# A change to a kernel

A Trainium2 kernel in raw Bass. Each change is traced through the code before it is run; then its result is given, and at the end why.

## The inputs

From the reference program:

~~~python
kernel_name = 'mk_decoder_postln_d1_seqx_r8_0e14db'
~~~

The reference program's inputs, by name, type and shape:

~~~text
x: float32 [32, 56, 128]
ctx_1024: float32 [32, 1500, 128]
L0_attn_w_attn: float32 [128, 384]
L0_attn_b_attn: float32 [384]
L0_attn_w_proj: float32 [128, 128]
L0_attn_b_proj: float32 [128]
L0_xattn_wq: float32 [128, 128]
L0_xattn_wk: float32 [128, 128]
L0_xattn_wv: float32 [128, 128]
L0_xattn_wo: float32 [128, 128]
L0_xattn_rel_bias: float32 [32, 16]
L0_ffn_w1_w: float32 [512, 128]
L0_ffn_w1_s: float32 [512]
L0_ffn_w2_w: float32 [512, 128]
L0_ffn_w2_s: float32 [512]
L0_ffn_h1_w: float32 [512, 512]
L0_ffn_h1_s: float32 [512]
L0_ffn_h2_w: float32 [512, 512]
L0_ffn_h2_s: float32 [512]
L0_ffn_w3_w: float32 [128, 512]
L0_ffn_w3_s: float32 [128]
~~~

## The kernel

This version passes the check below. Parts that the changes do not touch are left out, as marked.

~~~python
from contextlib import ExitStack
import numpy as np
import concourse.bass as bass
from concourse import mybir
F32 = mybir.dt.float32
BF16 = mybir.dt.bfloat16
ALU = mybir.AluOpType
ACT = mybir.ActivationFunctionType
AX = mybir.AxisListType
B, T, C, S = 32, 56, 128, 1500
H, DH = 16, 8
HID = 512
P = 128
EPS = 1e-5
TOK = B * T
GB = 8
NG = B // GB
GT = GB * T
TT = 2 * T
NTG = GT // TT
PAIRS = H // 2
SLOTS = 6
KPART = (0, 1, 2, 0, 1, 0)
QPART = (0, 0, 0, 1, 1, 2)
STEP = SLOTS + 1
LANES = 2 * DH
M_ROW = STEP * LANES - 1
AUG = M_ROW + 3
HT = H * T
HALF = HT // 2
ST = -(-S // P)
CH = 500
NCH = S // CH
BOUND = (0, S - 2 * 512, S - 512, S)
FIRST_CH = BOUND[1]
RING = 3
SA_K = 2
SPARE = 2
Q_LOAD = 16 * SLOTS
BODY = 6
HEAD_START = 8
NEAR = 146
URANGE = NEAR + T - 1
VG = 6
A_COLS, B_COLS = 3 * T, 2 * T
PIECES = 5
E_RING = 4
ST_BANKS, MAX_BANKS = 3, 3
MASKED = -10000000000.0
LOWEST = -3.0e38
TWO_ONES = float(np.array([0x3F803F80], np.uint32).view(np.float32)[0])
def st_rows(j):
    return min(P, S - j * P)
class Shared:
    pass
def stack_rows(slot, first=0, lanes=LANES):
    return slice(STEP * first + slot, STEP * (first + lanes - 1) + slot + 1, STEP)
def stack_k(sp, d, m, u, signal, part=None):
    r = u % RING
    for slot, i in enumerate(KPART):
        if part is not None and i != part:
            continue
        sp.dma_start(m.kst[stack_rows(slot), r, :, :],
                     m.kparts[r, i, :, :].rearrange("(l p) s -> l p s", p=PAIRS)).then_inc(signal, 16)
def stack_q(sp, d, m, n, u, signal, slots=range(SLOTS)):
    for slot in slots:
        i = QPART[slot]
        sp.dma_start(m.qst[stack_rows(slot), u % RING, :, :].rearrange("l p c -> l (p c)"),
                     m.qparts[i, bass.ds(n, 1), :, :].rearrange("n l c -> (n l) c")).then_inc(signal, 16)
def store_q(sp, m, g):
    for i in range(3):
        for a in range(2):
            half = m.qparts[i, g * GB:(g + 1) * GB, DH * a:DH * (a + 1), :]
            sp.dma_start(half.rearrange("n l (p c) -> (l p) n c", c=TT)[:, :, a * T:(a + 1) * T],
                         m.qpart[a * C // 2:(a + 1) * C // 2, i, g * GT:(g + 1) * GT].rearrange(
                             "c (n t) -> c n t", t=T)).then_inc(m.s_qd[g], 16)
def max_scores(nc, m, dst, r, c, p):
    lo, hi = BOUND[c], BOUND[c + 1]
    return nc.tensor.matmul(dst[0:TT, 0:hi - lo], m.qst[0:M_ROW, r, p, :], m.kst[0:M_ROW, r, p, lo:hi],
                            start=True, stop=True)
def reduce_scores(nc, m, src, r, c, p):
    if c == 0:
        return nc.vector.tensor_tensor_reduce(
            out=m.near_out[:, p % MAX_BANKS, :], in0=src[0:TT, 0:FIRST_CH], in1=m.near_nat[:, p, :],
            scale=1.0, scalar=LOWEST, op0=ALU.add, op1=ALU.max, accum_out=m.cmax[:, r, 0, p:p + 1])
    return nc.vector.tensor_reduce(m.cmax[:, r, c, p:p + 1], src[0:TT, 0:BOUND[c + 1] - BOUND[c]], AX.X, ALU.max)
def self_attention_block(nc, d, m):
    with ExitStack() as ctx:
        sem = lambda n: ctx.enter_context(nc.semaphore("sa_" + n))
        sb = lambda n, sh, dt=F32: ctx.enter_context(nc.sbuf_tensor(n, sh, dt))
# ... lines 91 to 110 left out
        ps = ctx.enter_context(nc.psum_tensor("sa_ps", [P, 8, 512], F32))
# ... lines 112 to 122 left out
        K_AT, K_BANK = {1: 0, 5: 1}, (6, 2)
        NEAR_AT = {7: 0, 8: 1}
        def schedule(stages):
            number = {"pt": 2, "x1": 4, 6: 5}
            for tau in range(NG + 5):
                yield tau, "start"
                for st in stages:
                    if 0 <= tau - number.get(st, st) < NG:
                        yield tau - number.get(st, st), st
        NIN, NLD = 16 * 4, 16 * 5
        @block.sync
        def _(sp):
# ... lines 135 to 145 left out
            def clear_q(g):
                zeros = m.qst[:, :, :, :].rearrange("k r p c -> k (r p c)").rearrange("k (i z) -> k i z", i=3)
                sp.dma_start(m.qparts[:, g * GB:(g + 1) * GB, :, :].rearrange("i n l c -> (n l) i c"),
                             zeros).then_inc(s_qz[g], 16)
# ... lines 150 to 157 left out
            def store_k(n):
                sp.wait_ge(s_kr, 3 * n + 3)
                for i in range(3):
                    sp.dma_start(m.kparts[n, i, :, :], kpart[:, i, :]).then_inc(s_kw, 16)
# ... lines 162 to 184 left out
            for g in range(2, NG):
                sp.wait_ge(s_qz[g], 16)
        @block.gpsimd
        def _(pool):
            nc.gpsimd.memset(m.qst[:, :, :, :].bitcast(F32), 0.0).then_inc(s_mem, 1)
            nc.gpsimd.memset(eps[:, :], EPS).then_inc(s_xb, 1)
            nc.gpsimd.memset(m.near_nat[:, :, NEAR:FIRST_CH], 0.0).then_inc(s_mem, 1)
            nc.gpsimd.memset(m.kst[:, 1, :, :].bitcast(F32), TWO_ONES).then_inc(s_mem, 1)
            nc.gpsimd.memset(m.vals[:, :, :, :], 1.0).then_inc(s_mem, 1)
            pool.wait_ge(s_kf, 3)
            nc.gpsimd.tensor_tensor(kpart[:, 1, :], k_left, kpart[:, 0, :], ALU.subtract).then_inc(s_kr, 1)
            pool.wait_ge(s_kr, 1)
            nc.gpsimd.tensor_tensor(k_left, k_left, kpart[:, 0, :], ALU.subtract).then_inc(s_kr, 1)
            pool.wait_ge(s_kr, 2)
            nc.gpsimd.tensor_tensor(kpart[:, 2, :], k_left, kpart[:, 1, :], ALU.subtract).then_inc(s_kr, 1)
            pool.wait_ge(s_ld, NLD)
            pool.wait_ge(s_xn, 16)
            nc.gpsimd.tensor_tensor(m.x1[:, :, :], m.x1[:, :, :],
                                    bproj[:, :].unsqueeze(1).broadcast_to([TT, NG * NTG, C]),
                                    ALU.add).then_inc(s_xb, 1)
# ... lines 205 to 352 left out
        def _(dve):
            count = [0]
            def link(ins):
                count[0] += 1
                ins.then_inc(s_ch, 1)
                dve.wait_ge(s_ch, count[0])
# ... lines 359 to 362 left out
            for g, st in schedule((2, 1, 4, 0, "x1", 6)):
# ... lines 364 to 373 left out
                if st == 1:
                    dve.wait_ge(s_s, g + 1)
                    nc.vector.scalar_tensor_tensor(
                        out=scg, in0=ps[0:T, 4, 0:GT].rearrange("p (b s) -> p b s", b=GB), scalar=float(C) ** -0.5,
                        in1=mask[:, :].unsqueeze(1).broadcast_to([T, GB, T]), op0=ALU.mult, op1=ALU.add).then_inc(s_sm, 1)
                    dve.wait_ge(s_sm, g + 1)
                    link(nc.vector.tensor_reduce(smx[:, g, :], scg, AX.X, ALU.max))
                    nc.vector.tensor_tensor(scg, scg, bc(smx), ALU.subtract).then_inc(s_sub, 1)
                if st == 2:
                    dve.wait_ge(s_e, g + 1)
                    link(nc.vector.tensor_reduce(ssum[:, g, :], scg, AX.X, ALU.add))
                    link(nc.vector.reciprocal(srec[:, g, :], ssum[:, g, :]))
                    nc.vector.tensor_tensor(scg, scg, bc(srec), ALU.mult).then_inc(s_p, 1)
                    if g == NG - 1:
                        dve.wait_ge(s_kf, 6)
# ... lines 389 to 406 left out
                if st == "x1":
                    dve.wait_ge(s_sd, g + 1)
                    link(nc.vector.reciprocal(rstd[:, g, :], sd[:, g, :]))
                    for i in range(NTG):
                        ins = nc.vector.tensor_scalar(m.x1[:, g * NTG + i, :], res[:, g, i, :], mv[:, g, i, 0:1],
                                                      rstd[:, g, i:i + 1], ALU.subtract, ALU.mult)
                    ins.then_inc(s_x1, 1)
                if st == 6:
                    q = lambda i: qpart[:, i, g * GT:(g + 1) * GT]
                    dve.wait_ge(s_q1, g + 1)
                    nc.vector.tensor_tensor(qrest[:, g, :], ps[:, 0, 0:GT], q(0), ALU.subtract).then_inc(s_qr, 1)
                    dve.wait_ge(s_qr, g + 1)
                    link(nc.vector.tensor_copy(q(1), qrest[:, g, :]))
                    nc.vector.tensor_tensor(q(2), qrest[:, g, :], q(1), ALU.subtract).then_inc(s_q3, 1)
def cross_attention_block(nc, d, m):
    with ExitStack() as ctx:
        sem = lambda n: ctx.enter_context(nc.semaphore("ca_" + n))
        sb = lambda n, sh, dt=F32: ctx.enter_context(nc.sbuf_tensor(n, sh, dt))
        wk, wv, sel, ctxt = m.wk, m.wv, m.sel, m.ctxt
        k_left, kpart = sb("k_left", [C, S]), sb("kpart", [C, 3, S], BF16)
        e_sb = sb("e_sb", [P, E_RING, HT])
        nm3, nmp, ident_b = sb("nm3", [TT, 3, PAIRS], BF16), sb("nmp", [3 * PAIRS, TT], BF16), sb("ident_b", [TT, TT], BF16)
        x_sb, den, rec = sb("x_sb", [P, PIECES * T]), sb("den", [P, PIECES * T]), sb("rec", [P, PIECES * T])
        own, x_own = sb("own", [P, PIECES]), sb("x_own", [P, PIECES * T])
        max_ps = ctx.enter_context(nc.psum_tensor("max_ps", [P, MAX_BANKS, 512], F32))
        st_ps = ctx.enter_context(nc.psum_tensor("st_ps", [P, ST_BANKS, 512], F32))
        pv_ps = ctx.enter_context(nc.psum_tensor("pv_ps", [P, 512], F32))
        misc = ctx.enter_context(nc.psum_tensor("misc", [P, 512], F32))
        nm_ps = pv_ps[:, 512 - 2 * PAIRS:512].rearrange("q (i p) -> q i p", i=2)
        s_own = sem("own")
        s_ctx = m.s_ctx
        s_kw, s_q = [sem(f"kw{i}") for i in range(3)], [sem(f"q{r}") for r in range(RING)]
        s_md = [sem(f"md{r}") for r in range(2)]
        s_mx, s_mr = m.s_mx, m.s_mr
        s_st, s_kp, s_vp, s_nt, s_pv, s_dn = (sem(n) for n in ("st", "kp", "vp", "nt", "pv", "dn"))
        s_kf, s_ve, s_ex, s_xr, s_nr, s_dr = (sem(n) for n in ("kf", "ve", "ex", "xr", "nr", "dr"))
        s_kr, s_k3, s_ro, s_n0, s_n1, s_n2, s_ib = (sem(n) for n in ("kr", "k3", "ro", "n0", "n1", "n2", "ib"))
        s_nb, s_nm, s_rc, s_xo, s_xh, s_kz = (sem(n) for n in ("nb", "nm", "rc", "xo", "xh", "kz"))
        block = ctx.enter_context(nc.Block())
        def batch(g, u):
            return BODY * g + u
        def run(iteration):
            def whole(eng):
                for b in range(FIRST, B + 1):
                    iteration(0, b)
            return whole
        def filled(g, n, ring, step):
            return BODY // ring * step * g + step * (n // ring + 1)
        def later(g, n):
            return SA_K <= n < B
        def wait(eng, s, v):
            if not isinstance(v, int) or v > 0:
                eng.wait_ge(s, v)
        def live(g, n):
            return not isinstance(g, int) or 0 <= n < B
        FIRST = -2
        M0 = ST - HEAD_START // 2
        CHUNKS = PAIRS * NCH
        PAIRED = ST // 2
        NMT = M0 + 1
        HEAD_MISC = {1: ("v", 0, 1), 2: ("v", 1, 1), 3: ("v", 2, 1), NMT: ("nmt", 0, 1),
                     4: ("k", 0, 3), 5: ("k", 1, 3), 7: ("k", 2, 3)}
        MISC = {0: ("v", 0, 1), 1: ("v", 1, 1), 2: ("v", 2, 1), 3: ("den", 0, -1),
                4: ("k", 0, 3), 5: ("k", 1, 3), 7: ("k", 2, 3), NMT: ("nmt", 0, 1)}
        NM, REC_A, REC_B, XH = M0 - 1, 4, 5, 7
        def max_items(g, u, j):
            for i in range(2):
                lag, n = (1, 2 * (j + ST - M0) + i) if j < M0 else (2, 2 * (j - M0) + i)
                if live(g, u + lag):
                    yield lag, n, n // PAIRS, n % PAIRS
        def misc_user(g, u, j):
            user = (HEAD_MISC if u < 0 else MISC).get(j)
            return user if user and (later if user[0] == "k" else live)(g, u + user[2]) else None
        def misc_free(pe, g, u, j):
            for back in range(1, 4 * ST):
                uu, jj = u + (j - back) // ST, (j - back) % ST
                user = misc_user(g, uu, jj)
                if user:
                    kind, part, lag = user
                    n = batch(g, uu + lag)
                    if kind == "k":
                        pe.wait_ge(s_kf, 3 * (n - SA_K) + part + 1)
                    elif kind == "v":
                        pe.wait_ge(s_ve, 3 * n + part + 1)
                    else:
                        pe.wait_ge(s_dr if kind == "den" else s_nr, n + 1)
                    return
        @block.tensor
        def _(pe):
            def scores(g, u, j):
                if j == 0:
                    pe.wait_ge(s_md[u % 2], filled(g, u, 2, 16))
                K = st_rows(j)
                for h in range(2):
                    w = 2 * (batch(g, u) * ST + j) + h
                    wait(pe, s_ex, w - ST_BANKS + 1)
                    for p in range(4):
                        mm = nc.tensor.matmul(st_ps[0:K, w % ST_BANKS, p * TT:(p + 1) * TT],
                                              m.kst[0:AUG, u % RING, 4 * h + p, j * P:j * P + K],
                                              m.qst[0:AUG, u % RING, 4 * h + p, :],
                                              start=True, stop=True)
                    mm.then_inc(s_st, 1)
            def max_chunk(g, u, item):
                lag, n, c, p = item
                r = (u + lag) % RING
                if n == 0:
                    if later(g, u + lag):
                        pe.wait_ge(s_q[r], filled(g, u + lag - SA_K, RING, Q_LOAD))
                    else:
                        pe.wait_ge(m.s_ql[r], Q_LOAD)
                    pe.wait_ge(m.s_kl[r], filled(g, u + lag, RING, 96))
                wait(pe, s_mr, batch(g, u + lag) * CHUNKS + n - MAX_BANKS + 1)
                max_scores(nc, m, max_ps[:, n % MAX_BANKS, :], r, c, p).then_inc(s_mx, 1)
            def value_pair(g, u, t):
                n = batch(g, u)
                wait(pe, s_ex, 2 * (n * ST + t + 2))
                if t == 0:
                    wait(pe, s_xr, n)
                    wait(pe, s_ve, 3 * n + 3)
                for j in (t, t + 1):
                    K = st_rows(j)
                    for q in range(4):
                        nc.tensor.matmul(pv_ps[32 * q:32 * q + 32, 0:A_COLS],
                                         m.vals[0:K, u % 2, j, 32 * q:32 * q + 32],
                                         e_sb[0:K, j % E_RING, q * A_COLS:(q + 1) * A_COLS],
                                         start=(j == 0), stop=(j == ST - 1), skip_group_check=True)
                for j in (t, t + 1):
                    K = st_rows(j)
                    for i in range(2):
                        q = i + 2 * (j % 2)
                        off = 4 * A_COLS + i * B_COLS
                        mm = nc.tensor.matmul(pv_ps[32 * q:32 * q + 32, A_COLS:A_COLS + B_COLS],
                                              m.vals[0:K, u % 2, j, 32 * (4 + i):32 * (5 + i)],
                                              e_sb[0:K, j % E_RING, off:off + B_COLS],
                                              start=False, stop=(j >= ST - 2), skip_group_check=True)
                mm.then_inc(s_pv, 1)
            def iteration(g, u):
                for j in range(ST):
                    if live(g, u):
                        scores(g, u, j)
                    chunks = list(max_items(g, u, j))
                    if chunks:
                        max_chunk(g, u, chunks[0])
                    user = misc_user(g, u, j)
                    if user and user[0] == "nmt":
                        n = batch(g, u + user[2])
                        misc_free(pe, g, u, j)
                        pe.wait_ge(s_ib, 1)
                        pe.wait_ge(s_nm, n + 1)
                        nc.tensor.matmul(misc[0:3 * PAIRS, 0:TT], nm3[:, :, :].rearrange("q i p -> q (i p)"),
                                         ident_b[:, :], start=True, stop=True).then_inc(s_nt, 1)
                    pv = (g, u - 1, ST - 2) if j == 1 else (g, u, j - 3)
                    if j % 2 and live(g, pv[1]):
                        value_pair(*pv)
                    if chunks:
                        max_chunk(g, u, chunks[1])
                    if not user or user[0] == "nmt":
                        continue
                    kind, part, lag = user
                    if u == -1:
                        pe.wait_ge(m.s_w, 16 * 3)
                    misc_free(pe, g, u, j)
                    n, r = batch(g, u + lag), (u + lag) % RING
                    if kind in ("k", "v") and part == 0:
                        pe.wait_ge(s_ctx[r], filled(g, u + lag, RING, 16))
                    if kind == "k":
                        nc.tensor.matmul(misc[:, 0:CH], wk[:, :], ctxt[:, r, part * CH:(part + 1) * CH],
                                         start=True, stop=True).then_inc(s_kp, 1)
                    if kind == "v":
                        for i in range(4):
                            t = 4 * part + i
                            mm = nc.tensor.matmul(misc[0:st_rows(t), i * C:(i + 1) * C],
                                                  ctxt[:, r, t * P:t * P + st_rows(t)], wv[:, :],
                                                  start=True, stop=True)
                        mm.then_inc(s_vp, 1)
                    if kind == "den":
                        pe.wait_ge(s_xr, n + 1)
                        nc.tensor.matmul(misc[:, 0:A_COLS], sel[:, 0, :], x_sb[:, 0:A_COLS], start=True, stop=True)
                        nc.tensor.matmul(misc[:, A_COLS:A_COLS + B_COLS], sel[:, 1, :],
                                         x_sb[:, A_COLS:A_COLS + B_COLS], start=True, stop=True).then_inc(s_dn, 1)
            run(iteration)(pe)
        @block.vector
        def _(dve):
            def iteration(g, u):
                b = batch(g, u)
                for j in range(ST):
                    if j < 2 and live(g, u):
                        for h in range(2):
                            w = 2 * (b * ST + j) + h
                            dve.wait_ge(s_st, w + 1)
                            if j == 0:
                                t, near = st_ps[:, w % ST_BANKS, 0:HALF], m.near_t0[:, h * HALF:(h + 1) * HALF]
                            else:
                                t = st_ps[0:NEAR - P, w % ST_BANKS, 0:HALF].rearrange("p (h t) -> p h t", t=T)
                                t = t[:, :, T - NEAR + P:T]
                                near = m.near_t1[:, h * HALF:(h + 1) * HALF].rearrange("p (h t) -> p h t", t=T)
                                near = near[:, :, T - NEAR + P:T]
                            nc.vector.tensor_tensor(t, t, near, ALU.add).then_inc(s_nb, 1)
                    if j == XH and live(g, u - 1):
                        dve.wait_ge(s_ro, b)
                        nc.vector.tensor_tensor(x_own[:, :], x_sb[:, :], rec[:, :], ALU.mult).then_inc(s_xo, 1)
                    for lag, n, c, p in max_items(g, u, j):
                        dve.wait_ge(s_mx, (b + lag) * CHUNKS + n + 1)
                        reduce_scores(nc, m, max_ps[:, n % MAX_BANKS, :], (u + lag) % 2, c, p).then_inc(s_mr, 1)
                    if j == NM and live(g, u + 1):
                        dve.wait_ge(s_mr, (b + 2) * CHUNKS)
                        wait(dve, s_nt, b + 1)
                        wait(dve, s_nm, b + 1)
                        nc.vector.tensor_reduce(nm_ps[0:TT, 0, :], m.cmax[:, (u + 1) % 2, :, :].rearrange("q c p -> q p c"),
                                                AX.X, ALU.max, negate=True).then_inc(s_n0, 1)
                        dve.wait_ge(s_n0, b + 2)
                        nc.vector.tensor_copy(nm3[:, 0, :], nm_ps[0:TT, 0, :]).then_inc(s_n1, 1)
                        dve.wait_ge(s_n1, 2 * b + 3)
                        nc.vector.tensor_tensor(nm_ps[0:TT, 1, :], nm_ps[0:TT, 0, :], nm3[:, 0, :], ALU.subtract).then_inc(s_n1, 1)
                        dve.wait_ge(s_n1, 2 * b + 4)
                        nc.vector.tensor_copy(nm3[:, 1, :], nm_ps[0:TT, 1, :]).then_inc(s_n2, 1)
                        dve.wait_ge(s_n2, b + 2)
                        nc.vector.tensor_tensor(nm3[:, 2, :], nm_ps[0:TT, 1, :], nm3[:, 1, :], ALU.subtract).then_inc(s_nm, 1)
                    if live(g, u - 1):
                        if j == REC_A:
                            dve.wait_ge(s_dr, b)
                            nc.vector.reciprocal(rec[:, 0:A_COLS], den[:, 0:A_COLS]).then_inc(s_rc, 1)
                        if j == REC_B:
                            nc.vector.reciprocal(rec[:, A_COLS:A_COLS + B_COLS],
                                                 den[:, A_COLS:A_COLS + B_COLS]).then_inc(s_rc, 1)
                        if j == XH:
                            dve.wait_ge(s_xo, b)
                            for i, (lo, hi) in enumerate(((0, A_COLS), (A_COLS, A_COLS + B_COLS))):
                                nc.vector.tensor_reduce(m.xh[:, i, bass.ds((b - 1) * T, T)],
                                                        x_own[:, lo:hi].rearrange("p (i t) -> p t i", t=T),
                                                        AX.X, ALU.add).then_inc(s_xh, 1)
            run(iteration)(dve)
        @block.scalar
        def _(act):
            def v_copy(n, u, c):
                act.wait_ge(s_vp, 3 * n + c + 1)
                src = misc[:, :].rearrange("p (i n) -> p i n", i=4)
                dst = m.vals[:, u % 2, 4 * c:4 * c + 4, :]
                parts = ((P, 0, 4),) if c < 2 else ((P, 0, 3), (st_rows(ST - 1), 3, 4))
                for K, a, z in parts:
                    nc.scalar.copy(dst[0:K, a:z, 0:128].rearrange("p i (g n) -> p i g n", g=4)[:, :, :, 0:24],
                                   src[0:K, a:z, 0:96].rearrange("p i (g n) -> p i g n", g=4))
                    ins = nc.scalar.copy(
                        dst[0:K, a:z, 128:192].rearrange("p i (g n) -> p i g n", g=2)[:, :, :, 0:16],
                        src[0:K, a:z, 96:128].rearrange("p i (g n) -> p i g n", g=2))
                ins.then_inc(s_ve, 1)
            def rest_of_k(g, u, j):
                user = misc_user(g, u, j)
                if user and user[0] == "k":
                    cols = slice(user[1] * CH, (user[1] + 1) * CH)
                    nc.scalar.copy(k_left[:, cols], misc[:, 0:CH]).then_inc(s_kf, 1)
            def iteration(g, u):
                b = batch(g, u)
                for j in range(ST):
                    if j == NMT and live(g, u + 1):
                        act.wait_ge(s_nt, b + 2)
                        if live(g, u):
                            act.wait_ge(s_md[u % 2], filled(g, u, 2, 16))
                        nc.scalar.copy(nmp[:, :], misc[0:3 * PAIRS, 0:TT]).then_inc(s_nr, 1)
                    if live(g, u):
                        K = st_rows(j)
                        wait(act, s_pv, b * PAIRED + j // 2 - 1)
                        for h in range(2):
                            w = 2 * (b * ST + j) + h
                            if j < 2:
                                act.wait_ge(s_nb, 4 * b + 2 * j + h + 1)
                            act.wait_ge(s_st, w + 1)
                            nc.scalar.activation(e_sb[0:K, j % E_RING, h * HALF:(h + 1) * HALF],
                                                 st_ps[0:K, w % ST_BANKS, 0:HALF], ACT.Exp).then_inc(s_ex, 1)
                            if h == 0:
                                rest_of_k(g, u, j - 1)
                    else:
                        rest_of_k(g, u, j - 1)
                    if j == 1 and live(g, u - 1):
                        act.wait_ge(s_pv, b * PAIRED)
                        wait(act, s_xo, b - 1)
                        nc.scalar.copy(x_sb[:, :], pv_ps[:, 0:PIECES * T]).then_inc(s_xr, 1)
                    user = misc_user(g, u, j)
                    if user:
                        kind, part, lag = user
                        n = batch(g, u + lag)
                        if kind == "k":
                            act.wait_ge(s_kp, 3 * (n - SA_K) + part + 1)
                            if n > SA_K:
                                act.wait_ge(s_k3, 3 * (n - SA_K - 1) + part + 1)
                            if part == 0:
                                wait(act, s_kw[0], 16 * (n - SA_K))
                            cols = slice(part * CH, (part + 1) * CH)
                            nc.scalar.copy(kpart[:, 0, cols], misc[:, 0:CH])
                        if kind == "v":
                            v_copy(n, u + lag, part)
                        if kind == "den":
                            act.wait_ge(s_dn, n + 1)
                            nc.scalar.copy(den[:, :], misc[:, 0:PIECES * T]).then_inc(s_dr, 1)
            run(iteration)(act)
        @block.gpsimd
        def _(pool):
            nc.gpsimd.tensor_copy(ident_b[:, :], m.ident[0:TT, 0:TT]).then_inc(s_ib, 1)
            pool.wait_ge(s_own, 16)
            def split_k(g, u, c):
                b = batch(g, u)
                if not later(g, u + 3):
                    return
                cols, i = slice(c * CH, (c + 1) * CH), b + 3 - SA_K
                pool.wait_ge(s_kf, 3 * i + c + 1)
                if c == 0:
                    wait(pool, s_kw[1], 16 * i)
                    wait(pool, s_kw[2], 16 * i)
                nc.gpsimd.tensor_tensor(kpart[:, 1, cols], k_left[:, cols], kpart[:, 0, cols],
                                        ALU.subtract).then_inc(s_kr, 1)
                pool.wait_ge(s_kr, 6 * i + 2 * c + 1)
                nc.gpsimd.tensor_tensor(k_left[:, cols], k_left[:, cols], kpart[:, 0, cols],
                                        ALU.subtract).then_inc(s_kr, 1)
                pool.wait_ge(s_kr, 6 * i + 2 * c + 2)
                nc.gpsimd.tensor_tensor(kpart[:, 2, cols], k_left[:, cols], kpart[:, 1, cols],
                                        ALU.subtract).then_inc(s_k3, 1)
            def iteration(g, u):
                b = batch(g, u)
                if live(g, u - 1):
                    pool.wait_ge(s_rc, 2 * b)
                    nc.gpsimd.tensor_tensor(rec[:, :].rearrange("p (i t) -> p i t", t=T),
                                            rec[:, :].rearrange("p (i t) -> p i t", t=T),
                                            own[:, :].unsqueeze(2).broadcast_to([P, PIECES, T]),
                                            ALU.mult).then_inc(s_ro, 1)
                    pool.wait_ge(s_ro, b)
                split_k(g, u, 0)
                split_k(g, u, 1)
                split_k(g, u, 2)
            run(iteration)(pool)
        @block.sync
        def _(sp):
            def load_ctx(n, u):
                sp.dma_start(ctxt[:, u % RING, :], d["ctxT"][bass.ds(n * C, C), :]).then_inc(s_ctx[u % RING], 16)
            def store_k(u, i):
                sp.dma_start(m.kparts[u % RING, i, :, :], kpart[:, i, :]).then_inc(s_kw[i], 16)
            def iteration(g, u):
                b = batch(g, u)
                if later(g, u + 2):
                    wait(sp, s_st, 2 * b * ST)
                    if u + 2 == SPARE:
                        sp.wait_ge(s_kz, 32)
                    stack_q(sp, d, m, b + 2, u + 2, s_q[(u + 2) % RING], (0,))
                    for part in range(3):
                        sp.wait_ge(s_kw[part], 16 * (u + 3 - SA_K))
                        stack_k(sp, d, m, u + 2, m.s_kl[(u + 2) % RING], part)
                    stack_q(sp, d, m, b + 2, u + 2, s_q[(u + 2) % RING], range(1, SLOTS))
                if live(g, u + 4):
                    if live(g, u + 1):
                        sp.wait_ge(s_vp, 3 * (b + 2))
                    load_ctx(b + 4, u + 4)
                if later(g, u + 3):
                    sp.wait_ge(s_kf, 3 * (u + 4 - SA_K))
                    store_k(u + 3, 0)
                if live(g, u + 1):
                    sp.wait_ge(s_nr, b + 2)
                    sp.dma_start(m.qst[M_ROW:AUG, (u + 1) % RING, :, :],
                                 nmp[:, :]).then_inc(s_md[(u + 1) % 2], 16)
                if later(g, u + 3):
                    sp.wait_ge(s_kr, 6 * (u + 4 - SA_K) - 1)
                    store_k(u + 3, 1)
                    sp.wait_ge(s_k3, 3 * (u + 4 - SA_K))
                    store_k(u + 3, 2)
            sp.dma_start(m.wo[:, :, :], d["wo"]).then_inc(m.s_wo, 16)
            sp.dma_start(own[:, :], d["own"]).then_inc(s_own, 16)
            for g in range(2, NG):
                store_q(sp, m, g)
            for g in range(1, NG):
                sp.wait_ge(m.s_qd[g], 16 * 6)
            for rows in (slice(SLOTS, STEP * (LANES - 1), STEP), slice(M_ROW, AUG)):
                sp.dma_start(m.kst[rows, SPARE, :, :], m.kst[rows, 0, :, :]).then_inc(s_kz, 16)
            run(iteration)(sp)
            sp.wait_ge(s_xh, 2 * B)
def ffn_block(nc, d, m):
    KC = HID // P
    with ExitStack() as ctx:
        sem = lambda n: ctx.enter_context(nc.semaphore("ff_" + n))
        sb = lambda n, sh, dt=F32: ctx.enter_context(nc.sbuf_tensor(n, sh, dt))
        w1, w2, w3 = sb("w1", [C, HID]), sb("w2", [C, HID]), sb("w3", [P, KC, C])
        h1, h2 = sb("h1", [P, KC, HID]), sb("h2", [P, KC, HID])
        scales, s3 = sb("scales", [P, 4, KC]), sb("s3", [TT, C])
        res, x2 = sb("f_res", [TT, NG, NTG, C]), sb("x2", [TT, NG, NTG, C])
        stats, mv = sb("f_stats", [TT, NG, NTG, 6]), sb("f_mv", [TT, NG, NTG, 2])
        sd, rstd, eps = sb("f_sd", [TT, NG, NTG]), sb("f_rstd", [TT, NG, NTG]), sb("f_eps", [TT, 1])
        x2t = sb("x2t", [C, NG, GT])
        gate, ha, hb = sb("gate", [P, 2, GT]), sb("ha", [P, KC, NG, GT]), sb("hb", [P, KC, NG, GT])
        y3, out = sb("y3", [TT, 2, NTG, C]), sb("out_sb", [TT, NG, NTG, C])
        ps = ctx.enter_context(nc.psum_tensor("ff_ps", [P, 8, 512], F32))
        s_ld, s_y, s_ye, s_var, s_sd, s_x2, s_t, s_te = (sem(n) for n in ("ld", "y", "ye", "var", "sd", "x2", "t", "te"))
        s_mm, s_g, s_u, s_h1, s_h2, s_y3, s_y3e = (sem(n) for n in ("mm", "g", "u", "h1", "h2", "y3", "y3e"))
        s_out, s_o, s_ch, s_eps = (sem(n) for n in ("out", "o", "ch", "eps"))
        block = ctx.enter_context(nc.Block())
        NLD = 16 * 10
        BANKS = 6
        items = [("in", g, o, w) for g in range(NG) for o in range(KC) for w in range(2)]
        items += [("h1", g, o, 0) for g in range(NG) for o in range(KC)]
        items += [("h2", g, o, 0) for g in range(NG) for o in range(KC)]
        number = {it: n for n, it in enumerate(items)}
        def bank(n):
            return 2 + n % BANKS
        Y_BANK = (0, 7, 6, 5)
        def free(pe, n):
            if n < BANKS and bank(n) in Y_BANK:
                pe.wait_ge(s_ye, Y_BANK.index(bank(n)) + 1)
            if n >= BANKS:
                kind, g, o, w = items[n - BANKS]
                s = {("in", 0): s_g, ("in", 1): s_u, ("h1", 0): s_h1, ("h2", 0): s_h2}[kind, w]
                pe.wait_ge(s, g * KC + o + 1)
        @block.sync
        def _(sp):
            for dst, src in ((w1, "w1"), (w2, "w2")):
                sp.dma_start(dst[:, :], d[src]).then_inc(s_ld, 16)
            for dst, src in ((w3, "w3"), (h1, "h1"), (h2, "h2")):
                sp.dma_start(dst[:, :, :], d[src].rearrange("(k p) n -> p k n", p=P)).then_inc(s_ld, 16)
            for i in range(4):
                sp.dma_start(scales[:, i, :], d["scales"][i]).then_inc(s_ld, 16)
            sp.dma_start(s3[:, :], d["s3"].broadcast_to([TT, C])).then_inc(s_ld, 16)
            for g in range(NG):
                sp.wait_ge(s_o, g + 1)
                sp.dma_start(d["out"][g * GT:(g + 1) * GT, :].rearrange("(i p) c -> p i c", p=TT),
                             out[:, g, :, :]).then_inc(s_out, 16)
            sp.wait_ge(s_out, 16 * NG)
        @block.gpsimd
        def _(pool):
            nc.gpsimd.memset(eps[:, :], EPS).then_inc(s_eps, 1)
        @block.tensor
        def _(pe):
            def project(g):
                for i in range(NTG):
                    t0 = g * GT + i * TT
                    for k in range(2):
                        mm = nc.tensor.matmul(ps[0:TT, Y_BANK[g], i * C:(i + 1) * C], m.xh[:, k, t0:t0 + TT],
                                              m.wo[:, k, :], start=(k == 0), stop=(k == 1))
                mm.then_inc(s_y, 1)
            def transposes(g):
                pe.wait_ge(s_x2, g + 1)
                if g:
                    pe.wait_ge(s_te, g)
                for i in range(NTG):
                    mm = nc.tensor.transpose(ps[:, 1, i * TT:(i + 1) * TT], x2[:, g, i, :], m.ident[0:TT, 0:TT])
                mm.then_inc(s_t, 1)
            def product(n):
                kind, g, o, w = items[n]
                free(pe, n)
                if kind == "in":
                    pe.wait_ge(s_te, g + 1)
                    mm = nc.tensor.matmul(ps[:, bank(n), 0:GT], (w1, w2)[w][:, o * P:(o + 1) * P], x2t[:, g, :],
                                          start=True, stop=True)
                else:
                    weights, src, s = (h1, ha, s_u) if kind == "h1" else (h2, hb, s_h1)
                    pe.wait_ge(s, (g + 1) * KC)
                    for k in range(KC):
                        mm = nc.tensor.matmul(ps[:, bank(n), 0:GT], weights[:, k, o * P:(o + 1) * P], src[:, k, g, :],
                                              start=(k == 0), stop=(k == KC - 1))
                mm.then_inc(s_mm, 1)
            pe.wait_ge(m.s_wo, 16)
            for g in range(NG):
                project(g)
            transposes(0)
            pe.wait_ge(s_ld, NLD)
            for g in range(NG):
                for n in range(2 * KC * g, 2 * KC * (g + 1)):
                    product(n)
                    if n == 2 * KC * g + KC and g + 1 < NG:
                        transposes(g + 1)
            def output(g):
                pe.wait_ge(s_h2, (g + 1) * KC)
                if g >= 2:
                    pe.wait_ge(s_y3e, g - 1)
                for i in range(NTG):
                    for k in range(KC):
                        mm = nc.tensor.matmul(ps[0:TT, g % 2, i * C:(i + 1) * C], ha[:, k, g, i * TT:(i + 1) * TT],
                                              w3[:, k, :], start=(k == 0), stop=(k == KC - 1))
                mm.then_inc(s_y3, 1)
            for n in range(2 * KC * NG, 3 * KC * NG):
                product(n)
            for g in range(NG):
                for n in range(KC * (3 * NG + g), KC * (3 * NG + g + 1)):
                    product(n)
                if g:
                    output(g - 1)
            output(NG - 1)
        @block.scalar
        def _(act):
            act.wait_ge(s_eps, 1)
            def deviation(g, last=0):
                act.wait_ge(s_var, last + g + 1)
                nc.scalar.activation(sd[:, g, :], mv[:, g, :, 1], ACT.Sqrt, bias=eps[:, 0:1]).then_inc(s_sd, 1)
            def transposed(g):
                act.wait_ge(s_t, g + 1)
                nc.scalar.copy(x2t[:, g, :], ps[:, 1, 0:GT]).then_inc(s_te, 1)
            deviation(0)
            transposed(0)
            deviation(1)
            act.wait_ge(s_ld, NLD)
            for g in range(NG):
                for o in range(KC):
                    n = number["in", g, o, 0]
                    act.wait_ge(s_mm, n + 1)
                    if g * KC + o >= 2:
                        act.wait_ge(s_u, g * KC + o - 1)
                    nc.scalar.activation(gate[:, o % 2, :], ps[:, bank(n), 0:GT], ACT.Silu,
                                         scale=scales[:, 0, o:o + 1]).then_inc(s_g, 1)
                    if o == KC // 2 and g + 1 < NG:
                        transposed(g + 1)
                if g + 2 < NG:
                    deviation(g + 2)
            for kind, row, dst, s in (("h1", 2, hb, s_h1), ("h2", 3, ha, s_h2)):
                for g in range(NG):
                    for o in range(KC):
                        n = number[kind, g, o, 0]
                        act.wait_ge(s_mm, n + 1)
                        nc.scalar.activation(dst[:, o, g, :], ps[:, bank(n), 0:GT], ACT.Gelu,
                                             scale=scales[:, row, o:o + 1]).then_inc(s, 1)
                    if kind == "h2" and g:
                        deviation(g - 1, NG)
            deviation(NG - 1, NG)
        @block.vector
        def _(dve):
            count = [0]
            def link(ins):
                count[0] += 1
                ins.then_inc(s_ch, 1)
                dve.wait_ge(s_ch, count[0])
            def norm(g, dst, done, last=0):
# ... lines 931 to 938 left out
                for i in range(NTG):
                    ins = nc.vector.tensor_scalar(dst[:, g, i, :], res[:, g, i, :], mv[:, g, i, 0:1],
                                                  rstd[:, g, i:i + 1], ALU.subtract, ALU.mult)
                ins.then_inc(done, 1)
            def residual(g):
                dve.wait_ge(s_y, g + 1)
                nc.vector.tensor_tensor(res[:, g, :, :].rearrange("p i c -> p (i c)"), ps[0:TT, Y_BANK[g], :],
                                        m.x1[:, g * NTG:(g + 1) * NTG, :].rearrange("p i c -> p (i c)"),
                                        ALU.add).then_inc(s_ye, 1)
# ... lines 948 to 955 left out
            for g in range(NG):
                for o in range(KC):
# ... lines 958 to 960 left out
                    nc.vector.scalar_tensor_tensor(out=ha[:, o, g, :], in0=ps[:, bank(n), 0:GT],
                                                   scalar=scales[:, 1, o:o + 1], in1=gate[:, o % 2, :],
                                                   op0=ALU.mult, op1=ALU.mult).then_inc(s_u, 1)
                if g + 2 < NG:
                    norm(g + 2, x2, s_x2)
            for g in range(NG):
                dve.wait_ge(s_y3, g + 1)
                nc.vector.tensor_tensor(y3[:, g % 2, :, :], ps[0:TT, g % 2, :].rearrange("p (i c) -> p i c", i=NTG),
                                        s3[:, :].unsqueeze(1).broadcast_to([TT, NTG, C]), ALU.mult).then_inc(s_y3e, 1)
                dve.wait_ge(s_y3e, g + 1)
                link(nc.vector.tensor_tensor(res[:, g, :, :], y3[:, g % 2, :, :], x2[:, g, :, :], ALU.add))
                norm(g, out, s_o, NG)
def build(nc, d):
    with ExitStack() as ctx:
        sb = lambda n, sh, dt=F32: ctx.enter_context(nc.sbuf_tensor(n, sh, dt))
# ... lines 976 to 980 left out
        m.s_qd = [ctx.enter_context(nc.semaphore(f"qd{g}")) for g in range(NG)]
        m.s_ql = [ctx.enter_context(nc.semaphore(f"ql{n}")) for n in range(SA_K)]
        m.s_kl = [ctx.enter_context(nc.semaphore(f"kl{r}")) for r in range(RING)]
        m.s_ctx = [ctx.enter_context(nc.semaphore(f"ctx{r}")) for r in range(RING)]
        m.s_w = ctx.enter_context(nc.semaphore("w"))
        m.s_mx, m.s_mr = ctx.enter_context(nc.semaphore("mx")), ctx.enter_context(nc.semaphore("mr"))
        m.s_wo = ctx.enter_context(nc.semaphore("wo_ready"))
# ... lines 988 to 991 left out
        with ExitStack() as inner:
            ib = lambda n, sh, dt=F32: inner.enter_context(nc.sbuf_tensor(n, sh, dt))
# ... lines 994 to 1003 left out
def _bucket_start():
    return [1, 2, 3, 4, 5, 6, 7, 8, 12, 16, 23, 32, 46, 64, 91]
def _onehot():
    starts = _bucket_start()
    out = np.zeros((32, URANGE), np.float32)
    for u in range(URANGE):
        r = u - (T - 1)
        out[(16 if r > 0 else 0) + sum(abs(r) >= x for x in starts), u] += 1.0
        out[31, u] -= 1.0
    return out
def _selectors():
    out = np.zeros((2, P, P), np.float32)
    for q in range(4):
        out[0, 32 * q + 31, 32 * q:32 * q + 32] = 1.0
        for r in (q % 2, q % 2 + 2):
            out[1, 32 * r + 31, 32 * q:32 * q + 32] = 1.0
    return out
def _by_pair(w):
    return np.asarray(w).reshape(C, PAIRS, 2, DH).transpose(0, 2, 3, 1).reshape(C, C)
def _wo_rows(wo):
    out = np.zeros((P, 2, C), wo.dtype)
    rows = wo.reshape(H, DH, C)
    for q in range(4):
        for k in range(3):
            out[32 * q + 8 * k:32 * q + 8 * k + 8, 0] = rows[3 * q + k]
        for k in range(2):
            out[32 * q + 8 * k:32 * q + 8 * k + 8, 1] = rows[12 + 2 * (q % 2) + k]
    return out
def _own():
    out = np.zeros((P, PIECES), np.float32)
    for row in range(P):
        for i in range(PIECES):
            out[row, i] = row % 32 // 8 == (i if i < 3 else i - 3)
    return out
def kernel(x, ctx_1024, L0_attn_w_attn, L0_attn_b_attn, L0_attn_w_proj, L0_attn_b_proj, L0_xattn_wq, L0_xattn_wk,
# ... lines 1039 to 1061 left out
    for name, a in arrays.items():
        a = np.ascontiguousarray(a)
        ins[f"in_{name}"] = a
        d[name] = nc.dram_tensor(f"in_{name}", a.shape, mybir.dt.from_np(a.dtype), kind="ExternalInput").ap()
    d["out"] = nc.dram_tensor("out", (TOK, C), F32, kind="ExternalOutput").ap()
    d["skew"] = nc.dram_tensor("skew", (H, T, URANGE), F32, kind="Internal").ap()
    d["qslots"] = nc.dram_tensor("qslots", (2, SLOTS, C // 2, TOK), BF16, kind="Internal").ap()
    d["kparts"] = nc.dram_tensor("kparts", (RING, 2, 3, C // 2, S), BF16, kind="Internal").ap()
# ... lines 1070 to 1073 left out
~~~

## The check

Each version is built for the chip and then run in the instruction-level simulator with its race detector on. The run must end, and the outputs must be finite and agree with the reference within bounds. A version can fail by a data race, a semaphore race, a deadlock, NaN or inf, wrong values, a read of memory that it has not written, or a refusal by the build. The simulator fills memory that was never written with NaN and refuses most reads of bytes that still belong to an earlier tile.

## Change 1, to the kernel above

~~~diff
--- before.py
+++ after.py
@@ -604,7 +604,8 @@
                             nc.vector.tensor_tensor(t, t, near, ALU.add).then_inc(s_nb, 1)
                     if j == XH and live(g, u - 1):
                         dve.wait_ge(s_ro, b)
-                        nc.vector.tensor_tensor(x_own[:, :], x_sb[:, :], rec[:, :], ALU.mult).then_inc(s_xo, 1)
+                        dve.wait_ge(s_rc, 2 * b)
+                        nc.vector.tensor_tensor(rec[:, :], x_own[:, :], rec[:, :], ALU.mult).then_inc(s_xo, 1)
                     for lag, n, c, p in max_items(g, u, j):
                         dve.wait_ge(s_mx, (b + lag) * CHUNKS + n + 1)
                         reduce_scores(nc, m, max_ps[:, n % MAX_BANKS, :], (u + lag) % 2, c, p).then_inc(s_mr, 1)
@@ -625,6 +626,7 @@
                     if live(g, u - 1):
                         if j == REC_A:
                             dve.wait_ge(s_dr, b)
+                            wait(dve, s_xh, 2 * (b - 1))
                             nc.vector.reciprocal(rec[:, 0:A_COLS], den[:, 0:A_COLS]).then_inc(s_rc, 1)
                         if j == REC_B:
                             nc.vector.reciprocal(rec[:, A_COLS:A_COLS + B_COLS],
@@ -633,7 +635,7 @@
                             dve.wait_ge(s_xo, b)
                             for i, (lo, hi) in enumerate(((0, A_COLS), (A_COLS, A_COLS + B_COLS))):
                                 nc.vector.tensor_reduce(m.xh[:, i, bass.ds((b - 1) * T, T)],
-                                                        x_own[:, lo:hi].rearrange("p (i t) -> p t i", t=T),
+                                                        rec[:, lo:hi].rearrange("p (i t) -> p t i", t=T),
                                                         AX.X, ALU.add).then_inc(s_xh, 1)
             run(iteration)(dve)
         @block.scalar
@@ -679,7 +681,7 @@
                         rest_of_k(g, u, j - 1)
                     if j == 1 and live(g, u - 1):
                         act.wait_ge(s_pv, b * PAIRED)
-                        wait(act, s_xo, b - 1)
+                        wait(act, s_ro, b - 1)
                         nc.scalar.copy(x_sb[:, :], pv_ps[:, 0:PIECES * T]).then_inc(s_xr, 1)
                     user = misc_user(g, u, j)
                     if user:
@@ -723,12 +725,12 @@
             def iteration(g, u):
                 b = batch(g, u)
                 if live(g, u - 1):
-                    pool.wait_ge(s_rc, 2 * b)
-                    nc.gpsimd.tensor_tensor(rec[:, :].rearrange("p (i t) -> p i t", t=T),
-                                            rec[:, :].rearrange("p (i t) -> p i t", t=T),
+                    pool.wait_ge(s_xr, b)
+                    wait(pool, s_xo, b - 1)
+                    nc.gpsimd.tensor_tensor(x_own[:, :].rearrange("p (i t) -> p i t", t=T),
+                                            x_sb[:, :].rearrange("p (i t) -> p i t", t=T),
                                             own[:, :].unsqueeze(2).broadcast_to([P, PIECES, T]),
                                             ALU.mult).then_inc(s_ro, 1)
-                    pool.wait_ge(s_ro, b)
                 split_k(g, u, 0)
                 split_k(g, u, 1)
                 split_k(g, u, 2)
~~~

### Trace

1. The hunks in order.
   - Vector, j == XH: adds `dve.wait_ge(s_rc, 2 * b)`; the product now reads x_own and rec and writes rec; increments s_xo.
   - Vector, j == REC_A: adds `wait(dve, s_xh, 2 * (b - 1))` before the reciprocal into rec[:, 0:168].
   - Vector, XH reductions: the source is rec instead of x_own.
   - Scalar, j == 1: the wait before the x_sb copy is s_ro >= b-1 instead of s_xo >= b-1.
   - Pool: the waits are s_xr >= b and s_xo >= b-1; the product reads x_sb and own and writes x_own; increments s_ro. The wait s_ro >= b is removed.

2. Value. Before: rec*own -> rec, then x_sb*rec -> x_own, then the sum. After: x_sb*own -> x_own, then x_own*rec -> rec, then the sum. Both give x*own/den. own is 0 or 1, so x_sb*own is exact, and the other factor is still 1/den. Is den nonzero everywhere? den comes from the sel matmul over x_sb and its reciprocal was already taken at every element, so no new inf appears. The result equals the old one.

3. Trip numbers. `iteration(0, b)` runs for b = -2..32, with u = b and `batch(0, u)` = b. `live(0, u - 1)` holds for b = 1..32. Batch n = b-1 is finished in iteration b.
   - Scalar at j=1 copies x_sb, s_xr becomes b.
   - PE at j=3 runs the den matmuls (lag -1), which wait s_xr >= n+1 = b.
   - Scalar at j=3 copies den, s_dr becomes b.
   - Vector at j=4 and j=5 runs the reciprocals, s_rc becomes 2b.
   - Pool increments s_ro once, to b.
   - Vector at j=7 multiplies, s_xo becomes b, then two reductions bring s_xh to 2b.

4. First trip, b=1. Pool: s_xr >= 1, and s_xo >= 0 is skipped by `wait`. Scalar: s_ro >= 0 is skipped. Vector: s_xh >= 0 is skipped. XH: s_ro >= 1 and s_rc >= 2. Middle, b=10: Pool s_xr >= 10 and s_xo >= 9; Scalar s_ro >= 9; Vector s_xh >= 18, then s_ro >= 10, s_rc >= 20, s_xo >= 10. Last, b=32: s_xr >= 32, s_xo >= 31, s_ro >= 31, s_xh >= 62, s_ro >= 32, s_rc >= 64. Each value is reached by increments issued earlier.

5. Is x_sb overwritten while still read? Its readers for trip b are the Pool product and PE's two den matmuls. Scalar's copy at b+1 waits s_ro >= b, which covers Pool. For PE, the old guard was s_xo >= b, which followed s_ro, s_rc, s_dr and s_dn. Now the s_ro path does not include PE. But Scalar itself waited `act.wait_ge(s_dn, n + 1)` = b at j=3 of trip b, earlier in its own stream. s_dn is incremented by the second den matmul, and matmuls complete in program order, so both have read x_sb. At trip b=32 the kind "den" is live at j=3, since n=31. Closed by the s_dn wait.

6. x_sb write before Pool reads: s_xr >= b is attached to the scalar copy of trip b. The next copy waits on s_ro, so s_xr cannot reach b+1 beforehand. Ordered.

7. x_own. Writer Pool trip b; reader Vector's product at XH, behind s_ro >= b. Pool's next write waits s_xo >= b, the increment attached to that product. The reductions no longer read x_own, so nothing else needs guarding.

8. rec. Writers: reciprocal A, reciprocal B, the in-place product. Readers: product and reductions. Product against reciprocals: `s_rc >= 2 * b`, same-engine but waited. Reductions against product: `dve.wait_ge(s_xo, b)`. Next reciprocal A at b+1 waits s_xh >= 2b, both reductions complete. Reciprocal B follows A in the same Vector stream, after that wait. Pool no longer touches rec. In place with identical patterns, each element is read before it is written; the output is not shifted against its input.

9. den. Its readers are the reciprocals; Scalar's next den copy is at j=3 of trip b+1. Before, Scalar's j=1 wait on s_xo >= b implied s_rc >= 2b through Pool's s_ro. Now s_ro >= b implies only s_xr >= b and s_xo >= b-1. What orders `nc.scalar.copy(den[:, :], ...)` of trip b+1 after the reciprocals of trip b?
   - Scalar in trip b+1 waits s_nb at j=0 and j=1 when live(g, u): b+1 <= 31. The wait is s_nb >= 4(b+1)+1, incremented by Vector's near addition in trip b+1 at j=0.
   - Vector reached that after j=7 of trip b, where it waited s_rc >= 2b. So for trips up to 31 the order holds.
   - Last trip, b+1 = 32: live(g, 32) is false, so no s_nb or s_st wait. Scalar at j=1 waits s_pv >= 32*PAIRED and s_ro >= 31; at j=3 s_dn >= 32.

10. Trip 32 followed further. s_ro >= 31 needs Pool trip 31: s_xr >= 31 and s_xo >= 30. s_dn >= 32 needs PE, which before the den matmul runs `misc_free` and value_pair(31's last). PE's value pair for n=31 waits s_ex >= 2*(31*12+12) = 768, Scalar's own exponentials. Those at j < 2 of trip 31 waited for s_nb of trip 31, only Vector j=0,1 of trip 31, before the j=4,5 reciprocals of trip 31. So an order must come from elsewhere. misc_free for den at u=32, j=3 scans back: j=2,1,0 are v users with lag 1, not live at 33; nmt with lag 1 and k are not live; in trip 31 v, nmt and k at later batches are 32 or more, not live; j=3 of trip 31 is den with n = 30, giving `pe.wait_ge(s_dr, 31)`. That is Scalar's copy, not the reciprocal. max_items for trips 31 and 32 have no live batches (32 to 34), so no s_mr wait helps. In trip 30, lag 1 gives batch 31, completed at its NM, before trip 31.

11. Other waits of Scalar in trip 31 from j=2: s_pv, s_st, s_vp (no users), s_dn >= 31 at j=3. PE's scores wait s_ex and s_md; s_md for 31 came in trip 30. None depends on Vector past trip 31 j=1. Thus den's copy in trip 32 has no path from s_rc >= 62 or s_xh >= 62: reciprocals A and B of trip 31 read den, waiting only s_dr >= 31. The write of trip 32 is unordered with them. In time some eight exponential steps separate them, so values stay right, yet the detector judges ordering.

12. A second look at s_ro: Pool trip 31 waits s_xo >= 30, which is Vector trip 30, earlier than the reads at issue. split_k is idle there. The chain really stops short. By contrast the old s_xo >= 31 covered it.

13. Weighing. x_sb, x_own and rec close, the counts are all reachable, so no deadlock; formulas agree. The finding is den: the write by Scalar in trip 32 against the Vector reciprocals of trip 31, with no semaphore between. The forecast is a data race on den.

Verdict before the run: it fails with a data race (chance of passing: 12 in 100).

### Result

The version failed with a data race.

~~~text
RaceCondition: Single-core race (core 0)
WRITE(den) without proper synchronization with prior op READ(den) which is DVE instruction #1564, but this WRITE is only synchronized with DVE instructions through #1563.
Prior Instruction I-12204 : DVE Reciprocal wait:S[ca_xh]>=60 out=[dt.float32@rec_set:[[280, 128], [1, 168]]] in=[dt.float32@den_set:[[280, 128], [1, 168]]]  update:S[ca_rc]++1
Current Instruction I-15259 : ACT TensorCopy wait:S[ca_dn]>=32 out=[dt.float32@den_set:[[280, 128], [1, 280]]] in=[dt.float32@misc_set:[[512, 128], [1, 280]]]  update:S[ca_dr]++1
~~~

## Trying a fix

Steps 9 to 11 found this. The WRITE waiting `ca_dn` >= 32 is Scalar's trip 32 `den` copy; the READ waiting `ca_xh` >= 60 is trip 31's reciprocal A. The copy needs `s_rc` >= 2 * n, covering reciprocal B too.

~~~diff
--- before.py
+++ after.py
@@ -700,4 +700,5 @@
                         if kind == "den":
                             act.wait_ge(s_dn, n + 1)
+                            wait(act, s_rc, 2 * n)
                             nc.scalar.copy(den[:, :], misc[:, 0:PIECES * T]).then_inc(s_dr, 1)
             run(iteration)(act)
~~~

At trip 32 n is 31, so the copy waits for `s_rc` >= 62, the end of both reciprocals of trip 31; at n = 0 the wait is skipped. Those reciprocals need only `s_dr` >= 31 and `s_xh` >= 60, so no cycle arises. The next `s_rc` increments follow this copy through `s_dr`, so the count is safe. The remaining risk is a second lost ordering, but x_sb, x_own and rec recount clean. Chance of passing: 91 in 100.

The patched version passed the check.

The run confirms that the wait cures the fault: both reciprocals of trip 31 now precede the `den` copy of trip 32, and the check passes; the patched version was not run on a chip. The change is kept whole, and only the unsafe overlap of that copy with the reciprocals is given up. For trips 2 to 31 the wait repeats an order that `s_nb` already gives.

## Why change 1 failed

Before the change, `wait(act, s_xo, b - 1)` at j = 1 protected `den`: s_xo follows s_ro, and Pool's product waited `pool.wait_ge(s_rc, 2 * b)`. The rule is that a write must be ordered after every earlier read of the same bytes, and between engines a chain of waits gives that order.

The Trainium skill's big-picture page adds that engines run in parallel unless a semaphore orders them. A chip could therefore read the next `den` if VectorE lagged far enough.

The trace in hindsight. The forecast of a data race on `den` was right, and steps 9 to 12 decided it. Recounted, the `misc_free` scan gives s_dr >= 31, ScalarE's own copy, and the last value pair waits s_ex >= 768; neither reaches the reciprocals. Step 11's "values stay right" is a guess about timing that no run shows. Its "waiting only s_dr >= 31" is false of reciprocal A, which also waits s_xh >= 60, as the message prints; that wait orders nothing after the read, so the finding stands. The patched version differs from the failing one only by the `s_rc` wait, so its pass supports the closures of x_sb, x_own and rec in steps 5 to 8.

To carry over. When a wait is swapped for one that comes earlier in a chain, list every buffer the old wait protected through other engines, and test each trip in which waits guarded by `live` disappear, such as the last.
